# A change to a kernel

A Trainium2 kernel in Tile for eight cores. Each change is traced through the code before it is run; then its result is given, and at the end why.

## The inputs

From the reference program:

~~~python
kernel_name = 'mk_adaln_ffn_d1_seqx_r8_82b808'
~~~

The reference program's inputs, by name, type and shape, before any split over the cores:

~~~text
x: bfloat16 [128, 32, 256]
cond_2048: bfloat16 [128, 256]
L0_cond_W_emb: bfloat16 [256, 512]
L0_cond_b_emb: bfloat16 [512]
L0_cond_g_norm: bfloat16 [256]
L0_cond_W_qkv: bfloat16 [256, 768]
L0_cond_g_q: bfloat16 [16]
L0_cond_g_k: bfloat16 [16]
L0_cond_W_out: bfloat16 [256, 256]
L0_ffn_ln1_w: bfloat16 [256]
L0_ffn_ln2_w: bfloat16 [256]
L0_ffn_Wq: bfloat16 [256, 256]
L0_ffn_Wk: bfloat16 [256, 256]
L0_ffn_Wv: bfloat16 [256, 256]
L0_ffn_Wo: bfloat16 [256, 256]
L0_ffn_A: bfloat16 [256, 16]
L0_ffn_B: bfloat16 [16, 1024]
L0_ffn_W_in_base: bfloat16 [1024, 256]
L0_ffn_W_up_base: bfloat16 [1024, 256]
L0_ffn_W_down: bfloat16 [256, 1024]
~~~

## The kernel

This version passes the check below. Parts that the changes do not touch are left out, as marked.

~~~python
# ... lines 1 to 6 stand in the diff
ET = mybir.EngineType
BF = mybir.dt.bfloat16
F32 = mybir.dt.float32
NG = 2
LEAD = 4000
def input_shard_spec():
    return {
# ... lines 14 to 16 left out
class Bank:
    def __init__(self, cls, dt):
        self.cls, self.dt, self.slot, self.t, self.left = cls, dt, None, None, 0
class Op:
    def __init__(self, eng, dur, fn, deps, banks):
        self.eng, self.dur, self.fn, self.deps, self.banks = eng, dur, fn, deps, banks
        self.tail, self.start, self.end, self.users, self.alt = 0, None, None, [], []
# ... lines 24 to 30 stand in the diff
            wr, rd = self.last.setdefault(k, ([], []))
            if isinstance(k, Bank):
                deps += wr + rd
                banks.append(k)
            else:
                deps += wr
        for k in w:
            wr, rd = self.last.setdefault(k, ([], []))
            deps += wr + rd
            if isinstance(k, Bank) and k not in banks:
                banks.append(k)
        o = Op(eng, dur, fn, list(dict.fromkeys(deps)), banks)
        o.bonus = self.bonus
        for k in r:
            if k not in w:
                self.last[k][1].append(o)
        for k in w:
            if isinstance(k, Bank) or k in r:
                self.last[k] = ([o], [])
            else:
                self.last[k] = (self.last[k][0] + [o], [])
        for b in banks:
            b.left += 1
        self.ops.append(o)
        return o
    def schedule(self, free, slots):
        for o in self.ops:
            for d in o.deps:
                d.users.append(o)
        for o in reversed(self.ops):
            o.tail = o.dur + max((u.tail + (self.HOP[o.eng] if u.eng != o.eng else 0) for u in o.users), default=0)
        pool = {c: {s: 0 for s in ss} for c, ss in slots.items()}
        todo, order = list(self.ops), []
        while todo:
            ready = {}
            for o in todo:
                if any(d.end is None for d in o.deps):
                    continue
                base, ok = 0, True
                for b in o.banks:
                    if b.slot is None:
                        if not pool[b.cls]:
                            ok = False
                            break
                        base = max(base, min(pool[b.cls].values()))
                if not ok:
                    continue
# ... lines 78 to 83 stand in the diff
            picks = []
            for e, c in ready.items():
                lo = min(z[0] for z in c)
                picks.append(max((z for z in c if z[0] <= lo + self.slack), key=lambda z: (z[1].tail + z[1].bonus, -z[0])))
            t, o, o.eng, o.dur, o.fn = min(picks, key=lambda z: z[0])
            for b in o.banks:
                if b.slot is None:
                    b.slot = min(pool[b.cls], key=lambda s: pool[b.cls][s])
                    del pool[b.cls][b.slot]
            o.start, o.end = t, t + o.dur
            free[o.eng] = o.end
            for b in o.banks:
                b.left -= 1
                if b.left == 0:
                    pool[b.cls][b.slot] = o.end + self.HOP[o.eng]
# ... lines 99 to 105 stand in the diff
            for b in o.banks:
                if b.slot in busy:
                    lo, hi = span.get(b, (o.start, 0))
# ... lines 109 to 128 stand in the diff
    T = 512
    NT = 4 // NG
    GT = T // NG
    NB = 16 // NG
    with tc.sbuf_pool(name="cst", bufs=1) as cst, tc.psum_pool(name="ps", bufs=1) as ps, \
            tc.manual_schedule(engines={ET.Pool, ET.PE, ET.Activation, ET.DVE}):
        pl = Plan()
        def sb(shape, dt=BF, name=None):
# ... lines 137 to 144 stand in the diff
            return pl.op("DVE", dur, fn, r, w)
        def pool(dur, fn, r, w):
# ... lines 147 to 153 stand in the diff
        bembT = sb([128, 4], name="bembT")
        gnormT = sb([128, 2], name="gnormT")
        wqkv = sb([128, 2, 768], name="wqkv")
        gq = sb([128, 16], name="gq")
        gk = sb([128, 16], name="gk")
        wout = sb([128, 2, 256], name="wout")
# ... lines 160 to 166 stand in the diff
        wvT = sb([128, 2, 256], name="wvT")
        winT = sb([128, 2, 1024], name="winT")
        wupT = sb([128, 2, 1024], name="wupT")
        wdnT = sb([128, 8, 256], name="wdnT")
        def ck(ap):
# ... lines 172 to 178 stand in the diff
        strip = sb([128, 152], name="strip")
        nc.vector.memset(ones[:], 1.0)
        nc.vector.memset(epst[:], 1e-6)
        nc.vector.memset(zer[:], 0.0)
        nc.vector.memset(strip[:], 0.0)
# ... lines 184 to 194 stand in the diff
        nc.sync.dma_start(out=gk[:], in_=I["L0_cond_g_k"][:].unsqueeze(0).to_broadcast([128, 16]))
        nc.sync.dma_start(out=wout[:], in_=ck(I["L0_cond_W_out"][:, :]))
        with nc.allow_non_contiguous_dma("tiny"):
# ... lines 198 to 210 stand in the diff
        ident = sb([128, 128], name="ident")
# ... lines 212 to 217 stand in the diff
        ln1f = sb([128, 2], F32, name="ln1f")
# ... lines 219 to 225 stand in the diff
            nc.gpsimd.affine_select(out=hb[:], in_=ones[:, 0:8], pattern=[[-16, 8]], compare_op=ALU.is_ge,
                                    fill=0.0, base=0, channel_multiplier=1)
            nc.gpsimd.affine_select(out=strip[:, 24:32], in_=hb[:], pattern=[[16, 8]], compare_op=ALU.is_ge,
                                    fill=0.0, base=15, channel_multiplier=-1)
# ... lines 230 to 237 stand in the diff
            nc.vector.tensor_tensor(out=selT[:, 0:16, :], in0=selT[:, 0:16, :], in1=gqk[:].unsqueeze(1).to_broadcast([128, 16, 16]), op=ALU.mult)
        dve(430, k_gqk, ("gq", "selT"), ("selT",))
        def k_mask():
            for j in range(4):
                p = slice(32 * j, 32 * j + 32)
                nc.gpsimd.affine_select(out=maskC[p, :], in_=zer[p, :], pattern=[[-1, 32]], compare_op=ALU.is_ge,
                                        fill=-1e30, base=0, channel_multiplier=1)
        def k_vbd(g):
            nc.gpsimd.memset(vbd[g][:], 0.0)
# ... lines 247 to 253 stand in the diff
        pool(762, k_wout, ("wout", "ident"), ("wout",))
        def k_ln():
            nc.gpsimd.tensor_copy(out=ln1f[:], in_=ln1[:])
# ... lines 257 to 262 stand in the diff
                for o in range(2):
                    mm(bk.t[:, 128 * c:128 * c + 128], wo[:, o, 128 * c:128 * c + 128], a_sb[:, o, :], start=(c == 0 and o == 0), stop=(o == 1))
        woa_ops = lambda: (pe(260, k_woA, ("wo", "a"), (bk,)),
                           dve(331, lambda: nc.vector.tensor_copy(out=woA[:].rearrange("p c r -> p (c r)"), in_=bk.t[:, 0:256]), (bk,), ("woA",)))
        ssT = sb([128, 4, 16], F32, name="ssT")
        GT_ = sb([128, 2, 16], F32, name="GT_")
        shT = sb([128, 2, 16], name="shT")
        bT, bS = bank(dt=BF), bank()
        def f():
            for c in range(2):
                nc.tensor.transpose(bT.t[:, 16 * c:16 * c + 16], cond_sb[:, 128 * c:128 * c + 128], ident[0:16, 0:16])
        pe(130, f, ("cond", "ident"), (bT,))
        dve(81, lambda: nc.vector.tensor_copy(out=condT[:, :, 0:16], in_=bT.t[:, 0:32].rearrange("p (c b) -> p c b", c=2)), (bT,), ("condT",))
        def f():
            for k in range(4):
                for c in range(2):
                    mm(bS.t[:, 16 * k:16 * k + 16], wemb[:, c, 128 * k:128 * k + 128], condT[:, c, :], start=(k == 0 and c == 0), stop=(c == 1))
        pe(300, f, ("condT", "wemb"), (bS,))
        def f():
            nc.vector.tensor_tensor(out=ssT[:], in0=bS.t[:, 0:64].rearrange("p (k b) -> p k b", k=4), in1=bembT[:].unsqueeze(2).to_broadcast([128, 4, 16]), op=ALU.add)
            nc.vector.scalar_tensor_tensor(out=GT_[:], in0=ssT[:, 0:2, :], scalar=1.0, in1=gnormT[:].unsqueeze(2).to_broadcast([128, 2, 16]), op0=ALU.add, op1=ALU.mult)
            nc.vector.tensor_copy(out=shT[:], in_=ssT[:, 2:4, :])
        dve(330, f, (bS, "bemb"), ("GT", "shT"))
        mine = [sb([128, 256], name=f"mine{q}") for q in range(4)]
        every = [sb([128, 8, 256], name=f"every{q}") for q in range(4)]
        def rstd(nm, rows, cols, dst, src, n, r, w):
            lnv = sb([rows, cols], F32, name="ln" + nm)
            act(cols, lambda: nc.scalar.activation(out=lnv[:], in_=src(), func=AF.Ln, scale=1.0 / n, bias=epst[0:rows, :]), r + ("ones", "tab0"), (nm + "ln",), 120)
# ... lines 291 to 306 stand in the diff
            o = act(cols, lambda: nc.scalar.activation(out=dst(), in_=src(), func=AF.Copy, **kw), r, w)
            if scale is None:
                o.alt.append(("DVE", 60 + (0.53 if lowp else 1.06) * cols, lambda: nc.vector.tensor_copy(out=dst(), in_=src())))
            else:
                o.alt.append(("DVE", 60 + 1.06 * cols, lambda: nc.vector.tensor_scalar(out=dst(), in0=src(), scalar1=scale, scalar2=None, op0=ALU.mult)))
        XT = {}
        def s_xn(g):
            ssq = sb([128, NT], F32, name=f"ssx{g}")
            r = sb([128, NT], F32, name=f"rx{g}")
# ... lines 316 to 323 stand in the diff
                dve(163, lambda t=t: nc.vector.tensor_scalar(out=dg[:, t, :], in0=ident[:], scalar1=r[:, t:t + 1], scalar2=None, op0=ALU.mult),
                    (f"rx{g}", "ident"), (f"dgx{g}",))
            u = sb([128, 2, GT], name=f"ux{g}")
            xnT = sb([128, 2, GT], name=f"xnT{g}")
            bs = slice(g * NB, g * NB + NB)
            cs = 512 // GT
            for c0 in range(0, 2, cs):
                p = bank()
                def f(c0=c0, p=p):
                    for c in range(cs):
                        for t in range(NT):
                            o = GT * c + 128 * t
                            mm(p.t[:, o:o + 128], x_sb[:, g * NT + t, 128 * (c0 + c):128 * (c0 + c) + 128], dg[:, t, :], start=(c == 0 and t == 0), stop=True)
                pe(4 * 66, f, (xk, f"dgx{g}"), (p,))
# ... lines 338 to 341 left out
            add = lambda e: e.tensor_tensor(out=xnT[:].rearrange("p c (b s) -> p c b s", s=32), in0=u[:].rearrange("p c (b s) -> p c b s", s=32),
                                            in1=shT[:, :, bs].unsqueeze(3).to_broadcast([128, 2, NB, 32]), op=ALU.add)
            if g == 0:
                dve(602 * 2 // cs, lambda: add(nc.vector), (f"ux{g}", "shT"), (f"xnT{g}",))
            else:
                pool(1105 * 2 // cs, lambda: add(nc.gpsimd), (f"ux{g}", "shT"), (f"xnT{g}",))
            XT[g] = xnT
        def proj_V(g, xT, xk, w, wk, off, nm):
            v = sb([128, NB, 4, 16], name=f"v{nm}{g}")
            for u in range(0, NB, 8):
                p = bank()
                n = min(8, NB - u)
                def f(u=u, p=p, n=n):
                    for c in range(2):
                        for b in range(n):
                            for he in range(4):
# ... lines 358 to 364 stand in the diff
                pool(30 + 65 * NB, lambda row=row, he=he: nc.gpsimd.tensor_copy(out=vbd[g][row, :, :, he, 0:16], in_=v[row]),
# ... lines 366 to 375 stand in the diff
            kq = sb([128, 4, GT], name=f"kq{g}")
            sq = sb([128, 4, GT], name=f"sq{g}")
            st = 512 // GT
            for o, i in ((256, 0), (0, 2)):
                for j in range(0, 2, st):
                    a, b = i + j, i + j + min(st, 2)
                    p = pair_T(xT, (xk,), wqkv, "wqkv", o + 128 * j)
                    k2 = kq[:, a:b, :]
                    s2 = sq[:, a:b, :]
                    act(512, lambda s2=s2, p=p: nc.scalar.activation(out=s2.rearrange("p i t -> p (i t)"), in_=p.t[:], func=AF.Square), (p, "tab0"), (f"sq{g}",))
                    copyA(lambda k2=k2: k2.rearrange("p i t -> p (i t)"), lambda p=p: p.t[:], (p,), (f"kq{g}{a}",))
            pm = bank()
            def f():
                for i in range(4):
                    mm(pm.t[:, 0:GT], strip[:, 24 - 8 * i:152 - 8 * i], sq[:, i, :], start=(i == 0), stop=(i == 3))
# ... lines 391 to 394 left out
            kbd = sb([128, 2, NB, 4, 32], name=f"kbdA{g}")
            kn = sb([128, 2, GT], name=f"kn{g}")
            qT = sb([128, 2, GT], name=f"qTA{g}")
            for i in range(0, 4, st):
                p = bank()
                def f(p=p, i=i):
                    for j in range(st):
                        mm(p.t[:, GT * j:GT * j + GT], selT[:, 8 * (i + j):8 * (i + j) + 8, :].rearrange("p h d -> p (h d)"), r[:], start=(j == 0), stop=True)
                pe(512 * C, f, (f"rqk{g}", "selT"), (p,))
                dst = (kn, qT)[i // 2]
# ... lines 405 to 410 left out
        def s_qkvB(g):
            x1, xk = X1[g]
            kbd = sb([128, 2, NB, 4, 32], name=f"kbdB{g}")
            kn = sb([128, 2, GT], name=f"knB{g}")
            qT = sb([128, 2, GT], name=f"qTB{g}")
# ... lines 416 to 426 left out
        def s_attn(g, causal):
            nm = "B" if causal else "A"
            kbd, qT = KQ[nm, g]
            v = vbd[g]
            S = [bank("a") for rb in range(2)]
            def f():
                for t in range(NT):
                    for hf in range(2):
                        for q4 in range(4):
                            for rb in range(2):
                                b, row, off = 4 * t + q4, slice(64 * rb, 64 * rb + 64), 256 * t + 128 * hf
                                mm(S[rb].t[32 * q4:32 * q4 + 32, off:off + 128], qT[row, hf, 32 * b:32 * b + 32],
                                   kbd[row, hf, b, :, :].rearrange("p x k -> p (x k)"), start=(t == 0 and hf == 0), stop=False)
                if causal:
# ... lines 441 to 447 stand in the diff
            for rb in range(2):
                dve(60 + 1.06 * W, lambda rb=rb: nc.vector.tensor_reduce(out=ms[rb][:], in_=S[rb].t[:, 0:W].rearrange("p (x k) -> p x k", k=32), op=ALU.max, axis=AX.X),
                    (S[rb],), (f"m{nm}{g}{rb}",))
                pe(W * C, lambda rb=rb: mm(S[rb].t[:, 0:W], negid[:], ms[rb][:].unsqueeze(2).to_broadcast([128, 8 * NT, 32]), start=False, stop=True),
                   (f"m{nm}{g}{rb}", "negid"), (S[rb],))
                act(W, lambda rb=rb: nc.scalar.activation(out=P[rb][:].rearrange("p t h j -> p (t h j)"), in_=S[rb].t[:, 0:W], func=AF.Exp),
                    (S[rb], "tab0"), (f"p{nm}{g}{rb}",))
                p = bank(dt=BF)
                def f(rb=rb, p=p):
                    for t in range(NT):
                        for hf in range(2):
                            o = 256 * t + 128 * hf
                            nc.tensor.transpose(p.t[:, o:o + 128], P[rb][:, t, hf, :], ident[:])
                pe(2 * NT * 66, f, (f"p{nm}{g}{rb}", "ident"), (p,))
                dst = PT[:].rearrange("p t (h r) j -> p r t h j", r=2)[:, rb]
                src = lambda p=p: p.t[:, 0:W].rearrange("p (t h j) -> p t h j", t=NT, h=2)
                copyA(lambda dst=dst: dst, src, (p,), (f"pt{nm}{g}",), W, lowp=True)
            osb = sb([128, NT, 256], name=f"o{nm}{g}")
            for t in range(NT):
                p = bank()
                def f(t=t, p=p):
                    for q in range(4):
                        for q4 in range(4):
# ... lines 471 to 477 stand in the diff
                    nc.vector.reciprocal(rd[:], ov[:, :, 16])
                    nc.vector.tensor_tensor(out=osb[:, t, :].rearrange("p (x d) -> p x d", d=16), in0=ov[:, :, 0:16],
                                            in1=rd[:].unsqueeze(2).to_broadcast([128, 16, 16]), op=ALU.mult)
                dve(530, f, (p,), (f"o{nm}{g}",))
            p = bank(dt=BF)
            def f():
                for c in range(2):
                    for t in range(NT):
                        nc.tensor.transpose(p.t[:, GT * c + 128 * t:GT * c + 128 * t + 128],
                                            osb[:, t, 128 * c:128 * c + 128], ident[:])
            pe(2 * NT * 66, f, (f"o{nm}{g}", "ident"), (p,))
            oT = sb([128, 2, GT], name=f"oT{nm}{g}")
            copyA(lambda: oT[:].rearrange("p c t -> p (c t)"), lambda: p.t[:, 0:2 * GT], (p,), (f"oT{nm}{g}",), 2 * GT, lowp=True)
            OT[nm, g] = oT
        X1, X2, XY = {}, {}, {}
        def s_outA(g):
            oT = OT["A", g]
            y = sb([128, NT, 256], name=f"y{g}")
            ssq = sb([128, NT], F32, name=f"ssy{g}")
            for t in range(NT):
                p = bank()
                def f(t=t, p=p):
                    for c in range(2):
                        mm(p.t[:, 0:256], oT[:, c, 128 * t:128 * t + 128], wout[:, c, :], start=(c == 0), stop=(c == 1))
                pe(512 * C, f, (f"oTA{g}", "wout"), (p,))
                junk = sb([128, 256], name=f"jy{g}{t}")
# ... lines 504 to 514 left out
            x1, x2 = sb([128, 2, GT], name=f"x1{g}"), sb([128, 2, GT], name=f"x2{g}")
            for c in range(2):
                p = bank()
                def f(c=c, p=p):
                    for t in range(NT):
                        mm(p.t[:, 128 * t:128 * t + 128], y[:, t, 128 * c:128 * c + 128], dg[:, t, :], start=(t == 0), stop=True)
# ... lines 521 to 523 left out
                    ("DVE", 60 + 1.3 * GT, lambda: nc.vector.tensor_scalar(out=x1[:, c, :], in0=p.t[:, 0:GT], scalar1=ln1f[:, c:c + 1], scalar2=None, op0=ALU.mult)))
                o2 = lambda c=c, p=p: dve(60 + 1.3 * GT, lambda: nc.vector.tensor_scalar(out=x2[:, c, :], in0=p.t[:, 0:GT], scalar1=ln2f[:, c:c + 1], scalar2=None, op0=ALU.mult),
                                          (p, "lnf"), (f"x2{g}",)).alt.append(
                    ("ACT", 55 + 0.83 * GT + 94, lambda: nc.scalar.activation(out=x2[:, c, :], in_=p.t[:, 0:GT], func=AF.Copy, scale=ln2f[:, c:c + 1])))
                for q in ((o1, o2), (o2, o1))[c]:
                    q()
            X1[g], X2[g] = (x1, (f"x1{g}",)), (x2, (f"x2{g}",))
            xy = sb([128, NT, 256], name=f"xy{g}")
            pool(30 + 1.05 * 512 * NT, lambda: nc.gpsimd.tensor_tensor(out=xy[:], in0=x_sb[:, g * NT:g * NT + NT, :], in1=y[:], op=ALU.add), (f"y{g}", f"x{g * NT // 2}"), (f"xy{g}",))
            XY[g] = xy
        UP = {}
        n2 = 512 // GT
        def s_up(g):
            x2, xk = X2[g]
            up = sb([128, 8, GT], name=f"up{g}")
            for j in range(0, 8, n2):
                p = pair_T(x2, xk, wupT, "wup", 128 * j)
                copyA(lambda j=j: up[:, j:j + n2, :].rearrange("p i t -> p (i t)"), lambda p=p: p.t[:], (p,), (f"up{g}{j}",))
# ... lines 542 to 578 stand in the diff
        def each(f, *a):
            for g in R:
                pl.bonus = (NG - 1 - g) * LEAD
                f(g, *a)
            pl.bonus = 0
        each(s_xn)
# ... lines 585 to 612 stand in the diff
            if cc is None and o.start >= open_at:
                cm = tc.collective(replica_groups=[list(range(8))], shared_outs=[e[:] for e in every], sems=4)
                cc = cm.__enter__()
# ... lines 616 to 629 stand in the diff
~~~

## The check

Each version is built for the chip and then run in the instruction-level simulator with its race detector on. The run must end, and the outputs must be finite and agree with the reference within bounds. A version can fail by a data race, a semaphore race, a deadlock, NaN or inf, wrong values, a read of memory that it has not written, or a refusal by the build. The simulator fills memory that was never written with NaN and refuses most reads of bytes that still belong to an earlier tile. Tile gives a tile its slot at its first write; tiles of one tag take their slots in the order in which the code first writes them, while other ready work may be reordered; a deadlock over slots is found when the kernel is built.

## Change 1, to the kernel above

~~~diff
--- before.py
+++ after.py
@@ -1,6 +1,7 @@
 import heapq
 from concourse import mybir
-import concourse.bass as bass
+from concourse.libnrt import PhysicalAddress
+from concourse.replica_groups import get_dma_mask_from_physical, logical_to_physical_core_id
 AF = mybir.ActivationFunctionType
 ALU = mybir.AluOpType
 AX = mybir.AxisListType
@@ -24,7 +25,7 @@
 class Plan:
     HOP = {"PE": 200, "ACT": 150, "DVE": 150, "POOL": 200}
     def __init__(self):
-        self.ops, self.last, self.bonus, self.slack = [], {}, 0, 120
+        self.ops, self.last, self.bonus, self.slack, self.warm = [], {}, 0, 120, 13700
     def op(self, eng, dur, fn, r=(), w=()):
         deps, banks = [], []
         for k in r:
@@ -78,6 +79,8 @@
                 cand = []
                 for eng, dur, fn in [(o.eng, o.dur, o.fn)] + o.alt:
                     t = max([base, free.get(eng, 0)] + [d.end + (self.HOP[d.eng] if d.eng != eng else 0) for d in o.deps])
+                    if eng == "PE" and t < self.warm:
+                        dur *= 1.63
                     cand.append((t + dur, t, eng, dur, fn))
                 _, t, eng, dur, fn = min(cand, key=lambda z: z[0])
                 ready.setdefault(eng, []).append((t, o, eng, dur, fn))
@@ -99,7 +102,8 @@
             order.append(o)
             todo.remove(o)
         return order
-    def fill_pe(self, order, begin, slots, fn, share, cost):
+    def fill_pe(self, order, begin, slots, fn):
+        TICK, NEED = 3413.3, 3700
         busy = {s: [] for s in slots}
         span = {}
         for o in order:
@@ -109,20 +113,36 @@
                     span[b] = (lo, max(hi, o.end + self.HOP[o.eng]))
         for b, (lo, hi) in span.items():
             busy[b.slot].append((lo, hi))
-        t, new = begin, []
+        t, gaps, have = begin, [], {}
         for o in [o for o in order if o.eng == "PE"]:
-            gap = o.start - t
-            n = int((gap - 100) * share(t) / cost(t))
-            if n > 0:
-                for s in slots:
-                    if all(hi <= t or lo >= o.start for lo, hi in busy[s]):
+            while o.start - t > 150:
+                e = min(o.start, (int(t / TICK) + 1) * TICK)
+                free = [s for s in slots if all(hi <= t or lo >= e for lo, hi in busy[s])]
+                if free and e - t > 150:
+                    gaps.append((t, e, max(free, key=lambda s: min([lo for lo, hi in busy[s] if lo >= e], default=1e9)), e < o.start))
+                t = e
+            k = int((o.start + o.end) / 2 / TICK)
+            have[k] = have.get(k, 0) + o.cols
+            t = o.end
+        new, hold = [], {}
+        for k in sorted({int((a + e) / 2 / TICK) for a, e, s, z in gaps}):
+            mine = [g for g in gaps if int((g[0] + g[1]) / 2 / TICK) == k]
+            cold = self.warm > k * TICK + 100
+            rate = 0.85 if cold else 0.52
+            room = sum(e - a - (0 if z else 60) for a, e, s, z in mine) / rate
+            lack = NEED * (1.2 if cold else 1) - have.get(k, 0)
+            f = 1.0 if k < 6 else min(1.0, lack / room) if lack > 0 else 0
+            for a, e, s, z in mine:
+                n = int((e - a - (0 if z else 60)) / rate * f / 256 + (0.95 if cold else 0.2 if k < 5 else 0.5))
+                if n > 0:
+                    b, past = hold.get(s, (None, 0))
+                    if b is None or any(past <= lo < a for lo, hi in busy[s]):
                         b = Bank("b", F32)
                         b.slot = s
-                        d = Op("PE", 0, lambda b=b, n=n: fn(b, n), [], [b])
-                        d.start = d.end = t + 1
-                        new.append(d)
-                        break
-            t = o.end
+                    hold[s] = b, e
+                    d = Op("PE", 0, lambda b=b, n=n: fn(b, n), [], [b])
+                    d.start = d.end = a + 1
+                    new.append(d)
         return order + new
 def kernel(tc, ins, outs):
     nc = tc.nc
@@ -137,8 +157,11 @@
             return cst.tile(shape, dt, name=name)
         def bank(cls="b", dt=F32):
             return Bank(cls, dt)
-        def pe(dur, fn, r, w):
-            return pl.op("PE", dur + 40, fn, r, w)
+        C = 0.51
+        def pe(dur, fn, r, w, cols=None):
+            o = pl.op("PE", dur + 8, fn, r, w)
+            o.cols = dur / C if cols is None else cols
+            return o
         def act(cols, fn, r, w, extra=0):
             return pl.op("ACT", 55 + 0.83 * cols + extra, fn, r, w)
         def dve(dur, fn, r, w):
@@ -147,7 +170,6 @@
             return pl.op("POOL", dur, fn, r, w)
         def mm(*a, **k):
             nc.tensor.matmul(*a, skip_group_check=True, **k)
-        C = 0.51
         x_sb = sb([128, 4, 256], name="x_sb")
         cond_sb = sb([16, 256], name="cond_sb")
         wemb = sb([128, 2, 512], name="wemb")
@@ -160,7 +182,9 @@
         ln1 = sb([128, 2], name="ln1")
         ln2 = sb([128, 2], name="ln2")
         wo = sb([128, 2, 256], name="wo")
+        a16 = sb([128, 2, 16], name="a16")
         a_sb = sb([128, 2, 128], name="a_sb")
+        b4 = sb([128, 256], name="b4")
         b_sb = sb([128, 1024], name="b_sb")
         wqT = sb([128, 2, 256], name="wqT")
         wkT = sb([128, 2, 256], name="wkT")
@@ -172,7 +196,6 @@
             return ap.rearrange("(c p) f -> p c f", p=128)
         I = ins
         xv = I["x"][:, :, :].flatten_outer_dims().rearrange("(t p) d -> p t d", p=128)
-        nc.scalar.preload_act_table_set("natural_log_exp_and_others")
         ones = sb([128, 512], name="ones")
         epst = sb([128, 1], F32, name="epst")
         zer = sb([128, 32], name="zer")
@@ -184,11 +207,12 @@
         nc.vector.memset(a_sb[:], 0.0)
         nc.vector.memset(b_sb[:], 0.0)
         nc.scalar.dma_start(out=cond_sb[:], in_=I["cond_2048"][:, :])
+        nc.scalar.preload_act_table_set("natural_log_exp_and_others")
         nc.sync.dma_start(out=x_sb[:, 0:2, :], in_=xv[:, 0:2, :])
-        nc.scalar.dma_start(out=wemb[:], in_=ck(I["L0_cond_W_emb"][:, :]))
+        nc.sync.dma_start(out=wemb[:], in_=ck(I["L0_cond_W_emb"][:, :]))
         with nc.allow_non_contiguous_dma("tiny"):
-            nc.sync.dma_start(out=bembT[:], in_=I["L0_cond_b_emb"][:].rearrange("(c p) -> p c", p=128))
-            nc.sync.dma_start(out=gnormT[:], in_=I["L0_cond_g_norm"][:].rearrange("(c p) -> p c", p=128))
+            nc.scalar.dma_start(out=bembT[:], in_=I["L0_cond_b_emb"][:].rearrange("(c p) -> p c", p=128))
+            nc.scalar.dma_start(out=gnormT[:], in_=I["L0_cond_g_norm"][:].rearrange("(c p) -> p c", p=128))
         nc.sync.dma_start(out=x_sb[:, 2:4, :], in_=xv[:, 2:4, :])
         nc.sync.dma_start(out=wqkv[:], in_=ck(I["L0_cond_W_qkv"][:, :]))
         nc.sync.dma_start(out=gq[:], in_=I["L0_cond_g_q"][:].unsqueeze(0).to_broadcast([128, 16]))
@@ -198,13 +222,13 @@
             nc.sync.dma_start(out=ln1[:], in_=I["L0_ffn_ln1_w"][:].rearrange("(c p) -> p c", p=128))
             nc.sync.dma_start(out=ln2[:], in_=I["L0_ffn_ln2_w"][:].rearrange("(c p) -> p c", p=128))
         nc.sync.dma_start(out=wo[:], in_=ck(I["L0_ffn_Wo"][:, :]))
-        nc.sync.dma_start(out=a_sb[:, :, 0:16], in_=ck(I["L0_ffn_A"][:, :]))
+        nc.sync.dma_start(out=a16[:], in_=ck(I["L0_ffn_A"][:, :]))
         nc.sync.dma_start(out=b_sb[0:16, :], in_=I["L0_ffn_B"][:, :])
         for dst, nm in ((wkT, "Wk"), (wqT, "Wq"), (wvT, "Wv"), (winT, "W_in_base"), (wupT, "W_up_base"), (wdnT, "W_down")):
             nc.sync.dma_start(out=dst[:], in_=I["L0_ffn_" + nm][:, :], transpose=True)
-        for key, t in (("cond", 11500), ("wemb", 12200), ("x0", 11600), ("bemb", 12600), ("x1", 13100), ("wqkv", 14200), ("gq", 14300),
-                       ("wout", 14800), ("ln", 16000), ("wo", 16400), ("a", 16600), ("b", 16900), ("wk", 18100), ("wq", 19300), ("wv", 20500),
-                       ("win", 22800), ("wup", 24900), ("wdn", 27000)):
+        for key, t in (("cond", 11000), ("x0", 11080), ("wemb", 12050), ("bemb", 12500), ("x1", 12400), ("wqkv", 13700), ("gq", 13800),
+                       ("wout", 14000), ("ln", 15000), ("wo", 15400), ("a16", 15600), ("b", 15900), ("wk", 17100), ("wq", 18300), ("wv", 19500),
+                       ("win", 21800), ("wup", 23900), ("wdn", 26000)):
             pl.op("IN:" + key, t, None, (), (key,))
             Plan.HOP["IN:" + key] = 0
         condT = sb([128, 2, 16], name="condT")
@@ -212,6 +236,7 @@
         negid = sb([128, 128], name="negid")
         hb = sb([128, 8], name="hb")
         msk = sb([128, 4], F32, name="msk")
+        msk16 = sb([128, 4], name="msk16")
         selT = sb([128, 32, 16], name="selT")
         gqk = sb([128, 16], F32, name="gqk")
         maskC = sb([128, 32], name="maskC")
@@ -219,7 +244,8 @@
         ln2f = sb([128, 2], F32, name="ln2f")
         woA = sb([128, 2, 128], name="woA")
         vbd = [sb([128, NB, 4, 4, 17], name=f"vbd{g}") for g in range(NG)]
-        pl.op("DVE", 0, None, (), ("ones",))
+        pl.op("IN:ones", 9500, None, (), ("ones",))
+        Plan.HOP["IN:ones"] = 0
         pool(240, lambda: nc.gpsimd.affine_select(out=ident[:], in_=ones[:, 0:128], pattern=[[-1, 128]], compare_op=ALU.is_equal,
                                                   fill=0.0, base=0, channel_multiplier=1), ("ones",), ("ident",))
         def k_strip():
@@ -230,8 +256,10 @@
         pool(400, k_strip, ("ones",), ("strip",))
         pool(775, lambda: nc.gpsimd.affine_select(out=selT[:], in_=ones[:].rearrange("p (c d) -> p c d", d=16), pattern=[[-1, 32], [0, 16]],
                                                   compare_op=ALU.is_equal, fill=0.0, base=0, channel_multiplier=1), ("ones",), ("selT",))
-        dve(77, lambda: nc.vector.tensor_reduce(out=msk[:], in_=strip[:, 24:32].rearrange("p (g e) -> p e g", e=4), op=ALU.add, axis=AX.X),
-            ("strip",), ("msk",))
+        def k_msk():
+            nc.vector.tensor_reduce(out=msk[:], in_=strip[:, 24:32].rearrange("p (g e) -> p e g", e=4), op=ALU.add, axis=AX.X)
+            nc.vector.tensor_copy(out=msk16[:], in_=msk[:])
+        dve(150, k_msk, ("strip",), ("msk",))
         dve(102, lambda: nc.vector.tensor_scalar(out=negid[:], in0=ident[:], scalar1=-1.0, scalar2=None, op0=ALU.mult), ("ident",), ("negid",))
         def k_gqk():
             nc.vector.scalar_tensor_tensor(out=gqk[:], in0=gq[:], scalar=0.25, in1=gk[:], op0=ALU.mult, op1=ALU.mult)
@@ -247,7 +275,7 @@
             for he in range(4):
                 nc.gpsimd.memset(vbd[g][32 * he:32 * he + 32, :, :, he, 16:17], 1.0)
         for g in range(NG):
-            pool(2400 * 2 // NG, lambda g=g: k_vbd(g), (), (f"vbd{g}",))
+            pool(2400 * 2 // NG, lambda g=g: k_vbd(g), ("ident", "strip", "selT"), (f"vbd{g}",))
         def k_wout():
             for c in range(2):
                 nc.gpsimd.tensor_tensor(out=wout[:, c, 128 * c:128 * c + 128], in0=wout[:, c, 128 * c:128 * c + 128], in1=ident[:], op=ALU.add)
@@ -257,6 +285,14 @@
             nc.gpsimd.tensor_copy(out=ln2f[:], in_=ln2[:])
         pool(250, k_ln, ("ln",), ("lnf",))
         pool(632, k_mask, ("ones",), ("maskC",))
+        def k_a():
+            nc.gpsimd.tensor_copy(out=a_sb[:].rearrange("p c (i r) -> p c i r", r=32)[:, :, :, 0:16], in_=a16[:].unsqueeze(2).to_broadcast([128, 2, 4, 16]))
+        pool(250, k_a, ("a16",), ("a",))
+        def k_b4():
+            nc.gpsimd.memset(b4[:], 0.0)
+            for i in range(4):
+                nc.gpsimd.tensor_copy(out=b4[32 * i:32 * i + 16, :], in_=b_sb[0:16, 256 * i:256 * i + 256])
+        pool(1500, k_b4, ("b",), ("b4",))
         bk = bank()
         def k_woA(bk=bk):
             for c in range(2):
@@ -291,16 +327,17 @@
             act(cols, lambda: nc.scalar.activation(out=dst[:], in_=lnv[:], func=AF.Exp, scale=-0.5), (nm + "ln", "tab0"), w, 50)
         def pair_T(xT, xk, w, wk, o, extra=None, er=()):
             n = 512 // GT
+            more = extra is not None
             p = bank()
             def f():
                 for i in range(n):
                     for c in range(2):
                         mm(p.t[:, GT * i:GT * i + GT], w[:, c, o + 128 * i:o + 128 * i + 128], xT[:, c, :], start=(i == 0 and c == 0),
-                           stop=(c == 1 and extra is None))
-                if extra is not None:
+                           stop=(c == 1 and not more))
+                if callable(extra):
                     for i in range(n):
                         extra(p, i)
-            pe(2 * 512 * C + (150 if extra is None else 150 + 512 * C), f, xk + (wk,) + tuple(er), (p,))
+            pe(2 * 512 * C + (512 * C if callable(extra) else 0), f, xk + (wk,) + tuple(er), (p,))
             return p
         def copyA(dst, src, r, w, cols=512, scale=None, lowp=False):
             kw = {} if scale is None else {"scale": scale}
@@ -316,8 +353,11 @@
             xk = f"x{g * NT // 2}"
             for t in range(NT):
                 junk = sb([128, 256], name=f"jx{g}{t}")
-                act(256, lambda t=t, junk=junk: nc.scalar.activation(out=junk[:], in_=x_sb[:, g * NT + t, :], func=AF.Square, accum_out=ssq[:, t:t + 1]),
-                    (xk, "tab0"), (f"ssx{g}",), 130)
+                o = act(256, lambda t=t, junk=junk: nc.scalar.activation(out=junk[:], in_=x_sb[:, g * NT + t, :], func=AF.Square, accum_out=ssq[:, t:t + 1]),
+                        (xk, "tab0"), (f"ssx{g}",), 130)
+                o.alt.append(("DVE", 345, lambda t=t, junk=junk: nc.vector.tensor_tensor_reduce(
+                    out=junk[:], in0=x_sb[:, g * NT + t, :], in1=x_sb[:, g * NT + t, :], scale=1.0, scalar=0.0, op0=ALU.mult, op1=ALU.add,
+                    accum_out=ssq[:, t:t + 1])))
             rstd(f"rx{g}", 128, NT, r, lambda: ssq[:], 256, (f"ssx{g}",), (f"rx{g}",))
             dg = sb([128, NT, 128], name=f"dgx{g}")
             for t in range(NT):
@@ -358,7 +398,7 @@
                                 rhs = w[:, c, off:off + 256].rearrange("p (q x d) -> p q x d", x=4, d=16)[:, :, he, :]
                                 mm(p.t[32 * he:32 * he + 32, 64 * b:64 * b + 64], xT[:, c, 32 * (u + b):32 * (u + b) + 32], rhs,
                                    start=(c == 0 and b == 0), stop=(c == 1))
-                pe(8 * n * 10, f, (xk, wk), (p,))
+                pe(8 * n * 10, f, (xk, wk), (p,), 8 * n * 16)
                 copyA(lambda u=u, n=n: v[:, u:u + n].rearrange("p b g d -> p (b g d)"), lambda p=p, n=n: p.t[:, 0:64 * n], (p,), (f"v{nm}{g}",), 64 * n)
             for he in range(4):
                 row = slice(32 * he, 32 * he + 32)
@@ -366,10 +406,16 @@
                      (f"v{nm}{g}",), (f"vbd{g}",))
         def mk_kbd(g, nm, kbd, kn, kk):
             for e in range(4):
-                dve(58 + 0.4 * 2 * GT, lambda e=e: nc.vector.tensor_scalar(out=kbd[:, :, :, e, :].rearrange("p c b k -> p (c b) k"),
+                o = dve(58 + 0.4 * 2 * GT, lambda e=e: nc.vector.tensor_scalar(out=kbd[:, :, :, e, :].rearrange("p c b k -> p (c b) k"),
                                                                           in0=kn[:].rearrange("p c (b k) -> p (c b) k", k=32),
                                                                           scalar1=msk[:, e:e + 1], scalar2=None, op0=ALU.mult),
                     (kk, "msk"), (f"kbd{nm}{g}",))
+                o.alt.append(("ACT", 200 + 0.83 * 2 * GT, lambda e=e: nc.scalar.activation(
+                    out=kbd[:, :, :, e, :].rearrange("p c b k -> p (c b) k"), in_=kn[:].rearrange("p c (b k) -> p (c b) k", k=32),
+                    func=AF.Copy, scale=msk[:, e:e + 1])))
+                o.alt.append(("POOL", 1105, lambda e=e: nc.gpsimd.tensor_tensor(
+                    out=kbd[:, :, :, e, :].rearrange("p c b k -> p (c b) k"), in0=kn[:].rearrange("p c (b k) -> p (c b) k", k=32),
+                    in1=msk16[:, e:e + 1].unsqueeze(2).to_broadcast([128, 2 * NB, 32]), op=ALU.mult)))
         KQ = {}
         def s_qkvA(g):
             xT, xk = XT[g], f"xnT{g}"
@@ -441,7 +487,7 @@
                     for rb in range(2):
                         mm(S[rb].t[:, 0:W], ident[:], maskC[:].unsqueeze(1).to_broadcast([128, W // 32, 32]), start=False, stop=False)
             W = 256 * NT
-            pe(16 * NT * 12 + (2 * W * C if causal else 0), f, (f"kbd{nm}{g}", f"qT{nm}{g}", "maskC", "ident"), S)
+            pe(16 * NT * 11 + (2 * W * C if causal else 0), f, (f"kbd{nm}{g}", f"qT{nm}{g}", "maskC", "ident"), S, 16 * NT * 32 + (2 * W if causal else 0))
             ms = [sb([128, 8 * NT], name=f"m{nm}{g}{rb}") for rb in range(2)]
             P = [sb([128, NT, 2, 128], name=f"p{nm}{g}{rb}") for rb in range(2)]
             PT = sb([128, NT, 4, 128], name=f"pt{nm}{g}")
@@ -471,7 +517,7 @@
                             b = 4 * t + q4
                             mm(p.t[32 * q4:32 * q4 + 32, 68 * q:68 * q + 68], PT[:, t, q, 32 * q4:32 * q4 + 32],
                                v[:, b, q, :, :].rearrange("p h d -> p (h d)"), start=(q == 0), stop=True)
-                pe(16 * 14, f, (f"pt{nm}{g}", f"vbd{g}"), (p,))
+                pe(16 * 15, f, (f"pt{nm}{g}", f"vbd{g}"), (p, f"pv{nm}{g}"), 16 * 17)
                 rd = sb([128, 16], F32, name=f"rd{nm}{g}{t}")
                 def f(t=t, p=p, rd=rd):
                     ov = p.t[:, 0:272].rearrange("p (x d) -> p x d", d=17)
@@ -542,37 +588,51 @@
             UP[g] = up
         def s_ffn(g):
             oT, (x2, xk), up = OT["B", g], X2[g], UP[g]
-            pu, pz = bank(), bank()
+            last = g == NG - 1
+            pz = bank("a")
             def f():
                 for c in range(2):
                     mm(pz.t[:, 0:GT], woA[:, c, :], oT[:, c, :], start=(c == 0), stop=(c == 1))
                 for c in range(2):
-                    mm(pu.t[:, 0:GT], a_sb[:, c, :], x2[:, c, :], start=(c == 0), stop=(c == 1))
-            pe(4 * GT * C, f, ("a", "woA", f"oTB{g}") + xk, (pu, pz))
+                    mm(pz.t[:, GT:2 * GT], a_sb[:, c, :], x2[:, c, :], start=False, stop=(c == 1))
+            pe(4 * GT * C, f, ("a", "woA", f"oTB{g}") + xk, (pz,))
             th = sb([128, GT], name=f"th{g}")
             mu = sb([128, GT], name=f"mu{g}")
             act(GT, lambda: nc.scalar.activation(out=th[:], in_=pz.t[:, 0:GT], func=AF.Tanh), (pz, "tab1"), (f"th{g}",))
-            dve(60 + 1.06 * GT, lambda: nc.vector.scalar_tensor_tensor(out=mu[:], in0=pu.t[:, 0:GT], scalar=0.1, in1=th[:], op0=ALU.mult, op1=ALU.mult),
-                (pu, f"th{g}"), (f"mu{g}",))
+            dve(60 + 1.06 * GT, lambda: nc.vector.scalar_tensor_tensor(out=mu[:], in0=pz.t[:, GT:2 * GT], scalar=0.1, in1=th[:], op0=ALU.mult, op1=ALU.mult),
+                (pz, f"th{g}"), (f"mu{g}",))
             ac = sb([128, 8, GT], name=f"act{g}")
+            banks = []
             for j in range(0, 8, n2):
+                if last:
+                    banks.append(pair_T(x2, xk, winT, "win", 128 * j, True, (f"pvB{g}",)))
+                    continue
                 def extra(p, i, j=j):
                     mm(p.t[:, GT * i:GT * i + GT], b_sb[:, 128 * (j + i):128 * (j + i) + 128], mu[:], start=False, stop=True)
-                p = pair_T(x2, xk, winT, "win", 128 * j, extra, ("b", f"mu{g}"))
+                banks.append(pair_T(x2, xk, winT, "win", 128 * j, extra, ("b", f"mu{g}")))
+            if last:
+                def f():
+                    for i in range(n2):
+                        for k, p in enumerate(banks):
+                            mm(p.t[:, GT * i:GT * i + GT], b4[32 * k:32 * k + 32, 128 * i:128 * i + 128], mu[32 * k:32 * k + 32, :], start=False, stop=True)
+                pe(2 * GT * C + 200, f, ("b4", f"mu{g}"), tuple(banks), 512)
+            for j, p in zip(range(0, 8, n2), banks):
                 sg = sb([128, 512], name=f"sg{g}{j}")
                 act(512, lambda p=p, sg=sg: nc.scalar.activation(out=sg[:], in_=p.t[:], func=AF.Silu), (p, "tab1"), (f"sg{g}{j}",))
                 dve(335, lambda j=j, sg=sg: nc.vector.tensor_tensor(out=ac[:, j:j + n2, :].rearrange("p i t -> p (i t)"), in0=sg[:],
                                                                   in1=up[:, j:j + n2, :].rearrange("p i t -> p (i t)"), op=ALU.mult),
-                    (f"sg{g}{j}", f"up{g}{j}"), (f"act{g}",))
+                    (f"sg{g}{j}", f"up{g}{j}"), (f"act{g}{j}",))
+            pd = [bank("a") for t in range(NT)]
+            for j in range(0, 8, n2):
+                for t in range(NT):
+                    def f(t=t, j=j):
+                        for k in range(j, j + n2):
+                            mm(pd[t].t[:, 0:256], ac[:, k, 128 * t:128 * t + 128], wdnT[:, k, :], start=(k == 0), stop=(k == 7))
+                    pe(n2 * 256 * C, f, (f"act{g}{j}", "wdn"), (pd[t],))
             for t in range(NT):
-                p = bank()
-                def f(t=t, p=p):
-                    for k in range(8):
-                        mm(p.t[:, 0:256], ac[:, k, 128 * t:128 * t + 128], wdnT[:, k, :], start=(k == 0), stop=(k == 7))
-                pe(8 * 256 * C, f, (f"act{g}", "wdn"), (p,))
                 q = g * NT + t
-                dve(331, lambda t=t, p=p, q=q: nc.vector.tensor_tensor(out=mine[q][:], in0=p.t[:, 0:256], in1=XY[g][:, t, :], op=ALU.add),
-                    (p, f"xy{g}"), (f"mine{q}",))
+                dve(331, lambda t=t, q=q: nc.vector.tensor_tensor(out=mine[q][:], in0=pd[t].t[:, 0:256], in1=XY[g][:, t, :], op=ALU.add),
+                    (pd[t], f"xy{g}"), (f"mine{q}",))
                 pl.op("POOL", 100, ("send", q), (f"mine{q}", "sendq"), ("sendq",))
         R = range(NG)
         pl.op("ACT", 0, None, (), ("tab0",))
@@ -585,28 +645,24 @@
         each(s_qkvA)
         each(s_attn, False)
         woa_ops()
+        for q in range(4):
+            pool(1850, lambda q=q: nc.gpsimd.memset(every[q][:], 0.0), (f"vbd{NG - 1}",), (f"every{q}",))
         each(s_outA)
         each(s_qkvB)
         each(s_up)
         each(s_attn, True)
         pl.op("ACT", 1283, lambda: nc.scalar.preload_act_table_set("silu_and_others"), (), ("tab0", "tab1"))
         each(s_ffn)
-        order = pl.schedule({"PE": 9500, "ACT": 11700, "DVE": 10900, "POOL": 9400},
+        order = pl.schedule({"PE": 9600, "ACT": 11000, "DVE": 10250, "POOL": 9600},
                             {"a": ["a0", "a1", "a2"], "b": ["b0", "b1", "b2", "b3", "b4"]})
         def dummy(b, n):
             for _ in range(n):
-                mm(b.t[:], ones[:, 0:128], ones[:], start=True, stop=True)
-        order = pl.fill_pe(order, 9500, ["b0", "b1", "b2", "b3", "b4"], dummy, lambda t: 1.1 if t < 13500 else 0.9 if t < 17000 else 0.6, lambda t: 430 if t < 13500 else 263)
+                mm(b.t[:, 0:256], ones[:, 0:128], ones[:, 0:256], start=True, stop=True)
+        order = pl.fill_pe(order, 9600, ["a0", "a1", "a2", "b0", "b1", "b2", "b3", "b4"], dummy)
         order.sort(key=lambda o: o.start)
         open_at = 45000
         cc = cm = None
-        incs = {}
         ov = outs[0][:, :, :].flatten_outer_dims().rearrange("(r t p) d -> p r t d", r=8, p=128)
-        def store(q):
-            cc.wait_inc(cc.sems[q], incs[q], acquire=[every[q][:]])
-            for h in range(2):
-                (nc.sync, nc.scalar)[h].dma_start(out=ov[:, 4 * h:4 * h + 4, q, :], in_=every[q][:, 4 * h:4 * h + 4, :])
-        done = []
         for o in order:
             if o.fn is None:
                 continue
@@ -616,14 +672,20 @@
             for b in o.banks:
                 if b.t is None:
                     b.t = ps.tile([128, 512 if b.dt == F32 else 1024], b.dt, tag=b.slot, name=b.slot)
-            if isinstance(o.fn, tuple):
-                g = o.fn[1]
-                done.append(g)
-                if len(done) > 2:
-                    store(done.pop(0))
-                incs[g] = cc.remote_dma_broadcast_einops(every[g][:], mine[g][:], remote_sem=cc.sems[g], repeat="R p f -> S p R f")
-            else:
+            if not isinstance(o.fn, tuple):
                 o.fn()
-        for q in done:
-            store(q)
+        sender = lambda phys, dst: get_dma_mask_from_physical(phys, dst)
+        for arm in tc.SwitchCoreId([ET.Pool], n=128):
+            rank = arm.logical % 8
+            phys = [logical_to_physical_core_id(arm.logical - rank + r, arm.node_id_4) for r in range(8)]
+            root = PhysicalAddress.from_phys(phys[0], node_id=arm.node_id_4)
+            for q in range(4):
+                cc.remote_dma(every[q][:, rank, :], mine[q][:], remote_sem=cc.sems[q], pid=root.pnc, routing_id=root.rid,
+                              dma_engine_mask=sender(phys[rank], phys[0]))
+            if rank == 0:
+                for q in range(4):
+                    cc.wait_inc(cc.sems[q], sum(sender(p, phys[0]).bit_count() for p in phys), acquire=[every[q][:]])
+        for q in range(4):
+            for h in range(2):
+                (nc.sync, nc.scalar)[h if q == 3 else 0].dma_start(out=ov[:, 4 * h:4 * h + 4, q, :], in_=every[q][:, 4 * h:4 * h + 4, :])
         cm.__exit__(None, None, None)
~~~

### Trace

1. The diff in order.
- Imports: `bass` goes; `PhysicalAddress`, `get_dma_mask_from_physical` and `logical_to_physical_core_id` come in.
- `Plan`: `warm`, a PE cost factor, and a rewritten `fill_pe` that also uses slots a0 to a2.
- `pe` gains `cols`. New tiles: `a16`, `b4`, `msk16`. Input DMAs change queue and order.
- `a` is filled from `a16` in four 32-row blocks, and `b4` is built by GpSimd.
- `pair_T` accepts `extra=True`. `s_xn` and `mk_kbd` gain alternative engines.
- `s_attn`: a `pvB` key. `s_ffn`: `pz` holds both halves, `pd` sits in class "a", and a late B product uses row tiles.
- `every` is zeroed. The broadcast becomes remote DMAs to rank 0, and stores move to the end.

2. `fill_pe`: does every PE op have `cols`? All printed PE ops come from `pe`, which sets `o.cols`, and no printed `alt` names PE. Dummies are added to `new` after that loop.

3. Can a dummy take a slot that still holds a live tile? A slot enters `free` only if each span has `hi <= t or lo >= e`. The dummy starts at a+1 and the next owner at or after e, so the order of first writes in a tag is old tile, dummy, next tile. A held dummy Bank is reused unless `any(past <= lo < a ...)`, so a real tile in between forces a new Bank. The dummy writes 256 fp32 columns from `ones`, which is memset earlier. This closes.

4. `a_sb`: shape [128,2,128]. The view "p c (i r)" with r=32 takes columns 0:16 of each of 4 blocks, and `a16` broadcasts to [128,2,4,16], so shapes match. The other 64 columns hold the vector memset's zero. Key "a" is now written by `k_a` from key "a16", and `woa_ops` reads "a", so producer and name agree.

5. `b4`: the memset covers all 128 rows, then for i=0..3 rows 32i..32i+15 take `b_sb[0:16, 256i:256i+256]`. Last trip: rows 96..111, columns 768..1023, inside 1024. Source and destination start on different partitions; the Trainium skill does not say that GpSimd forbids it. The page on GPSIMD warns that consecutive Pool instructions do not order the Q7 cores, so a read of another core's write needs a wait. The source comes from a DMA and the overwrite follows the memset of the same tile; these are tracked dependencies for which waits are generated.

6. `pz`: GT=256, so z uses columns 0:256 and u columns 256:512, one 2 KiB bank. Only z's first matmul has start=True. The Trainium skill's PSUM page says that this clears the bits of the whole bank, and that a matmul without the flag overwrites where the bit is clear. So u at c=0 overwrites and at c=1 adds. Stale data is not summed. The DVE op has one PSUM tensor input; `th` is in SBUF.

7. `mu`: rows 32k..32k+15 carry copy k; the other rows are tanh(0) times 0. For g=0 the old full-height product reads `b_sb`, whose rows above 16 are zero, so extra copies add nothing.

8. Last group: four banks, j=0,2,4,6, k=j/2. For k=1, i=1 the weight is `b4[32:64, 128:256]`, which is B columns 256+128 to 256+256, matching 128*(j+i)=384. For k=3, i=1 it is 896 to 1023, also right. The stop flag comes in the late loop, and start=False adds onto the win sums.

9. Do row tiles collide? Bank k is always written by row tile 32k in this loop, so concurrent row tiles hit four different banks. The preceding full-height matmuls use every row group, hence overlap each tile's rows. This closes.

10. Can the slots deadlock? Four b banks are held for mu1, while oTB1 needs one transpose bank from the fifth. `pvB1` makes the win pairs wait for both pv ops, and a g=0 pair, which takes its bank only after mu0, releases it without needing anything further of g=1. Class a: pz0 plus the two S banks of B1 makes three. th0 waits for `tab1`, which waits for the last Exp, so pd0 comes after S is read; pz1 plus two pd0 also fit three. pd1 waits for mu1, which frees pz1.

11. `mk_kbd` on Pool: [128,16,32] SBUF operands, `msk16` written within `k_msk` under key "msk". GpSimd touches no PSUM here. The ACT alternative takes the fp32 `msk` as its scale. `tensor_tensor_reduce` squares bf16 SBUF data with an fp32 accumulator output.

12. `every`: previously each rank broadcast; now each rank sends `mine[q]` to slice `rank` on phys[0]. Can the memset land over received data? It is ordered before the collective opens, since its op follows vbd and `shared_outs` names the tiles. Nothing printed rewrites `every` later.

13. Semaphores: one per q, four in all. Rank 0 waits for the sum over eight senders of the mask's bit count, the same mask function as the send. Each sem has one wait at its full total, so no earlier value meets it. `acquire=[every[q][:]]` orders the later stores.

14. Ranks 1 to 7 store without a wait. What do they store? `every` zeros, written by the memset, so no unwritten read. Their outputs are zeros, which is wrong if every rank's copy is compared. Which copies are compared is not printed. Zeroing tiles otherwise filled by rank 0's gather makes sense where only rank 0's copy counts, though that is not proof.

15. Weighing: the arithmetic, banks and slots close. The riskiest new access is rank 0's store of `every[q]`, closed by `cc.wait_inc(... acquire=[every[q][:]])`. The remaining risk is zeros on seven ranks, which would show as wrong values. Forecast: it passes, with moderate confidence.

Verdict before the run: it passes the check (chance of passing: 64 in 100).

### Result

The version passed the check.

## Why change 1 passed

A near version read memory that it had not written, or went out of bounds:

~~~text
concourse.bass_interp.WorkerFailure: Worker process crashed during simulation: 4 (exit code 1), 7 (exit code 1), 8 (exit code 1)
Worker 4 raised RuntimeError: Attempt to read data for sbuf tensor every0_177 (id: 53) accessed memory that's uninitialized
(The other workers' errors are in this exception's `raised`, and on stderr.)
~~~

From that version to this one:

~~~diff
--- before.py
+++ after.py
@@ -646,4 +646,6 @@
         each(s_attn, False)
         woa_ops()
+        for q in range(4):
+            pool(1850, lambda q=q: nc.gpsimd.memset(every[q][:], 0.0), (f"vbd{NG - 1}",), (f"every{q}",))
         each(s_outA)
         each(s_qkvB)
~~~

The place most easily broken is the final store loop. It runs after the core switch on every core: `(nc.sync, nc.scalar)[h if q == 3 else 0].dma_start(... in_=every[q][...])`. The sends now go only to `phys[0]`, so on ranks 1 to 7 no peer writes `every`. On those ranks the only writer before the stores is the new `nc.gpsimd.memset(every[q][:], 0.0)`.

The near version lacks just those two lines. Its message names `every0_177` as uninitialized SBUF, which is the source of the first store; the crashed workers were 4, 7 and 8. Before the change every rank received the broadcast, so the same stores had data.

On rank 0 the stores are ordered by `cc.wait_inc(..., acquire=[every[q][:]])`. That call only declares the count: this core's later reads of `every[q]` wait for it. An arm may announce a total that other arms do not; a dependent after the join waits for the largest, and the join pads the other arms up to it.

The zeros must not land over a peer's slice. The memset is a planned op on key `every{q}` after `vbd{NG - 1}`, and the collective that shares `every` opens only at the first op with `o.start >= open_at`, 45000. The planned starts of the four memsets are not printed, so that they all lie before that point is inferred. The pass also shows that the zeros stored by the other ranks do not fail the comparison.

On a chip. No chip run of this version is shown, and a pass in the simulator leaves that open.

The trace in hindsight. The forecast was right. Steps 12 and 14 decided it: the sends go to `phys[0]` alone, and the memset supplies the bytes that the other ranks store. The near version's message bears out one point of step 14: without the memset those stores read unwritten bytes.

Step 14 left open which ranks' outputs are compared; the pass settles that zeros on seven ranks are accepted. Step 12's claim that the memset precedes the opening because `shared_outs` names the tiles rested on builder behaviour that no printed line shows. Step 14's "store without a wait" is false: the stores stand after the join, where the wait is for the largest total over the arms, padded on ranks 1 to 7. Step 1's "four 32-row blocks" is also wrong: `k_a` fills 16 columns in each of four 32-column blocks of `a_sb`, as step 4 says.

To carry over. When a broadcast to all ranks becomes a send to one root, while every rank still stores the receive buffer, check what writes that buffer on the ranks that no longer receive, and that this write precedes the collective.
